# A change to a kernel

A Trainium2 kernel in raw Bass. Each change is traced through the code before it is run; then its result is given, and at the end why.

## The inputs

From the reference program:

~~~python
kernel_name = 'mk_recurrent_d2_jaxref_r8_34a7ce'
~~~

The reference program's inputs, by name, type and shape:

~~~text
L0_attn_x: float32 [4, 1024, 128]
L0_attn_k1: float32 [16, 128]
L0_attn_k2: float32 [16, 128]
L0_attn_k3: float32 [16, 128]
L0_attn_a1: float32 [16, 64, 1]
L0_attn_a2: float32 [16, 64, 1]
L0_attn_b1: float32 [16, 64, 1]
L0_attn_b2: float32 [16, 64, 1]
L0_attn_c: float32 [16, 64, 1]
L0_attn_value_weight: float32 [16, 128, 64]
L0_attn_output_weight: float32 [16, 128, 64]
L0_ffn_norm_w: float32 [128]
L0_ffn_w_macro: float32 [4, 128]
L0_ffn_w_micro: float32 [4, 2, 128]
L0_ffn_w1: float32 [8, 256, 128]
L0_ffn_w2: float32 [8, 128, 256]
L1_attn_rby: float32 [3]
L1_attn_Wq: float32 [128, 128]
L1_attn_bq: float32 [128]
L1_attn_Wk: float32 [128, 128]
L1_attn_bk: float32 [128]
L1_attn_Wv: float32 [128, 128]
L1_attn_bv: float32 [128]
L1_attn_Wo: float32 [128, 128]
L1_attn_bo: float32 [128]
L1_attn_ln_gamma: float32 [128]
L1_attn_ln_beta: float32 [128]
L1_ffn_wqkv: float32 [2, 128, 1536]
L1_ffn_q_scale: float32 [2, 64]
L1_ffn_k_scale: float32 [2, 64]
L1_ffn_wo: float32 [2, 512, 128]
L1_ffn_ln_g: float32 [2, 128]
L1_ffn_ln_b: float32 [2, 128]
L1_ffn_w1: float32 [2, 128, 682]
L1_ffn_b1: float32 [2, 682]
L1_ffn_w2: float32 [2, 341, 128]
L1_ffn_b2: float32 [2, 128]
~~~

## The kernel

This version passes the check below. Parts that the changes do not touch are left out, as marked.

~~~python
from contextlib import ExitStack
import numpy as np
import concourse.bass as bass
from concourse import mybir
from concourse.alu_op_type import AluOpType as ALU
ACT = mybir.ActivationFunctionType
F32 = mybir.dt.float32
BF16 = mybir.dt.bfloat16
I32 = mybir.dt.int32
AX = mybir.AxisListType.X
B, N, W = 4, 1024, 128
P = 128
T = N // P
HALF = 512
# ... lines 15 to 17 left out
CH = HA // P
E, F = 8, 256
NG, EPG = 4, 2
LOOPS = 2
# ... lines 22 to 30 stand in the diff
DEPTH = 2
HC = [(c, min(P, HID - c)) for c in range(0, HID, P)]
KEYS = 2 * WIN
TWO_PI = 2.0 * np.pi
# ... lines 35 to 39 left out
def build(nc, d, out):
    with ExitStack() as ctx:
        def sb(name, shape, dt=F32):
            return ctx.enter_context(nc.sbuf_tensor(name, shape, dt))
        def sem(name):
            return ctx.enter_context(nc.semaphore(name))
        PS = ctx.enter_context(nc.psum_tensor("PS", [P, 8, HALF], F32))
        def pair(i):
            return PS[:, i:i + 2, :].rearrange("p a n -> p (a n)")
# ... lines 49 to 51 left out
        ident, upper, last_row, ones = res["ident"], res["upper"], res["last_row"], res["ones"]
# ... lines 53 to 64 left out
        x_in = sb("x_in", [P, T, W])
        xf = sb("xf", [P, T, W])
        s_at = sb("s_at", [P, T, W])
        zz = sb("zz", [P, T, W])
        x1 = sb("x1", [P, T, W])
# ... lines 70 to 72 left out
        xa, s1 = s_at, zz
# ... lines 74 to 83 left out
        def take(shape, dt=F32, at=None):
            n = int(np.prod(shape))
            words = n if dt == F32 else (n + 1) // 2
            if at is None:
                at = used[0]
                used[0] += words
            assert at + words <= 22528, (shape, at, words)
            v = arena[:, at:at + words]
            if dt == BF16:
                v = v.bitcast(BF16)
            names = " ".join(f"d{i}" for i in range(len(shape)))
            return v.rearrange(f"p ({names}) -> p {names}", **{f"d{i}": s for i, s in enumerate(shape)})
        nrow = take([N])
        u_a = take([2, N])
        u_k = take([2, N])
        sinb = take([2, N])
        ang = take([T, W // 2])
        ang_k = take([T, W // 2])
# ... lines 102 to 107 stand in the diff
        rsum = take([T, H0])
        alpha = take([T, H0])
        den0 = take([T, H0])
# ... lines 111 to 118 left out
        hs = take([4, N])
# ... lines 120 to 129 left out
        sw = take([T])
        um = take([T, NG])
        ue = take([T, NG])
# ... lines 133 to 140 stand in the diff
        at = pb_at
        qkf = take([2, N], F32, at); at += 2 * N
        qkr = take([2, N], F32, at); at += 2 * N
        qk3 = take([2, 3, N], BF16, at)
# ... lines 145 to 167 stand in the diff
        vl = take([T, INNER])
        vz = take([T, INNER])
        ssq = take([T, 2 * HL])
# ... lines 171 to 175 left out
        after = used[0]
        pl = take([3, 2, 4, KEYS])
        pt = take([2, 2, 4, P])
        olT = x_in[:].rearrange("p (q c) n -> p q c n", c=4)
        part = [take([2 * INNER], F32, after + i * 2 * INNER) for i in range(4)]
        hT = take([N], F32, after + 4 * 2 * INNER)
        flat = [v[:].rearrange("p t w -> p (t w)") for v in (tmp, x_in, s_at, tmp2)]
        qk_a = part[0:2] + flat[0:2]
        qk_b = flat[2:4]
        qk_sq = part[2:4]
        used[0] = 4 * (WIN + N)
        gl = take([2, N])
# ... lines 188 to 194 stand in the diff
        cleared dve_step act_step arrive""".split()
# ... lines 196 to 202 stand in the diff
                n[0] += 1
# ... lines 204 to 211 stand in the diff
            eng.drain().then_inc(S["arrive"], 1)
            eng.wait_ge(go, b + 1)
        block = ctx.enter_context(nc.Block())
        @block.sync
        def _(sp):
            for name, _, _ in RESIDENT:
                sp.dma_start(res[name][:], d[name]).then_inc(S0["w_loaded"], 16)
# ... lines 219 to 224 stand in the diff
            with sp.Fori(0, B) as b:
                x_next = d["x"][bass.ds(b + 1, 1)].rearrange("a (t p) w -> p (a t) w", p=P)
                ob_ = out[bass.ds(b, 1)].rearrange("a (t p) w -> p (a t) w", p=P)
# ... lines 228 to 287 stand in the diff
                sp.wait_ge(S["xf"], (2 * DEPTH - 1) * T)
                sp.dma_start(x_in[:], x_next).then_inc(x_loaded, 16)
                sp.wait_ge(S["obuf"], 1)
                sp.dma_start(ob_, tmp2[:]).then_inc(out_done, 16)
                sp.wait_ge(S["arrive"], ENGINES)
                for n in names:
                    if n not in l0_names:
                        sp.sem_clear(S[n])
                sp.sem_inc(go, 1)
                sp.wait_ge(out_done, b * 16 + 16)
                sp.sem_inc(S["out_gone"], 1)
            sp.wait_ge(x_loaded, 16 * (B + 1))
        @block.gpsimd
        def _(pool):
            with pool.Fori(0, B) as b:
                for t in range(T):
# ... lines 304 to 309 stand in the diff
                        if l * E + e:
# ... lines 311 to 338 stand in the diff
                        if t < T:
                            v = qk_a[u % 4]
                            pool.wait_ge(S["rotb"], u + 1)
# ... lines 342 to 355 left out
                    pool.wait_ge(S["xf"], (2 * l + 1) * T)
                    pool.wait_ge(S["hT"], 4 * l + 4)
                    pool.tensor_tensor(tmp2[:], xf[:], bc(res["b2f"][:, l], [P, T, W], 1), ALU.add)\
# ... lines 359 to 361 left out
        def _(act):
            act.wait_ge(S0["dve0"], 1)
            for i in range(2):
                for c in range(CH):
                    n = i * CH + c
                    act.wait_ge(S0["u_ready"], n + 1)
                    if n >= 2:
                        act.wait_ge(S0["p_ps"], n - 1)
                    act.activation(sinb[:, n % 2], u_a[:, n % 2], ACT.Sin, scale=6.283185).then_inc(S0["sn"], 1)
            act.wait_ge(S0["u_ready"], 2 * CH + 1)
            act.activation(pe_tok.rearrange("p t (f s) -> p t f s", s=2)[:, :, :, 0], ang, ACT.Sin)\
                .then_inc(S0["act0"], 1)
            act.activation(pe_tok.rearrange("p t (f s) -> p t f s", s=2)[:, :, :, 1], ang_k, ACT.Sin)\
                .then_inc(S0["act0"], 1)
            act.wait_ge(S0["p_read2"], 1)
            act.activation(p2e[:], p2s, ACT.Exp).then_inc(S0["act0"], 1)
            act.wait_ge(S0["act0"], 3)
            with act.Fori(0, B) as b:
                link = stepper(act, S["act_step"])
                for i in range(2):
                    act.wait_ge(S["xnT_ps"], 4 * i + 4)
                    act.copy(xT[:, i * HALF:i * HALF + HALF], PS[:, 6 + i, :]).then_inc(S["xnT"], 1)
                act.wait_ge(S["clipped"], 1)
                act.activation(ex, cl, ACT.Exp).then_inc(S["ex"], 1)
                for t in range(T):
# ... lines 387 to 389 left out
                    act.copy(csb[:, t % 2], pair(4 + 2 * (t % 2))).then_inc(S["csb"], 1)
                for t in range(T):
# ... lines 392 to 394 left out
                    act.copy(oT[:, t % 2].rearrange("p c n -> p (c n)"), pair(2 * (t % 2))).then_inc(S["oT"], 1)
# ... lines 396 to 399 left out
                for l in range(LOOPS):
# ... lines 401 to 405 left out
                    act.activation(re, re, ACT.Exp).then_inc(S["rt_ex"], 1)
                    for c in range(FC):
# ... lines 408 to 411 left out
                        act.activation(hs[:, c % 4], pair(2 * (c % 2)), ACT.Silu).then_inc(S["hs"], 1)
                act.wait_ge(S["z"], LOOPS * E)
                act.activation(tmp[:], zz[:], ACT.Silu).then_inc(S["g0"], 1)
                for i in range(2):
                    act.wait_ge(S["xaT_ps"], 4 * i + 4)
                    act.copy(xT[:, i * HALF:i * HALF + HALF], PS[:, i, :]).then_inc(S["xaT"], 1)
                for qk in range(2):
                    act.wait_ge(S["q_ps" if qk == 0 else "k_ps"], 1)
                    if qk == 0:
                        act.activation(qkf[:, 0], pair(2), ACT.Identity, bias=bqc, scale=cq).then_inc(S["qkf"], 1)
                    else:
                        act.activation(qkf[:, 1], pair(4), ACT.Identity, bias=res["bk"][:, 0:1]).then_inc(S["qkf"], 1)
                for qk in range(2):
                    act.wait_ge(S["qkf"], qk + 1)
                    act.copy(qk3[:, qk, 0], qkf[:, qk]).then_inc(S["bf1"], 1)
                for qk in range(2):
# ... lines 428 to 452 stand in the diff
                            k, tt = u - 4, t - 4
                            act.wait_ge(S["kq_ps"], 2 * k + 1)
                            act.copy(qT[:, :, P * tt:P * tt + P], PS[:, 6, :].rearrange("p (c n) -> p c n", c=4))\
                                .then_inc(S["kq"], 1)
                            act.wait_ge(S["kq_ps"], 2 * k + 2)
                            act.copy(kT[:, :, WIN + P * tt:WIN + P * tt + P],
                                     PS[:, 7, :].rearrange("p (c n) -> p c n", c=4)).then_inc(S["kq"], 1)
                        if t < T:
# ... lines 461 to 463 left out
                            act.activation(qk_sq[u % 2], pair(2 * (t % 2)), ACT.Square).then_inc(S["sq"], 1)
                            act.copy(vl[:, t], PS[:, 4 + t % 2, :]).then_inc(S["vl"], 1)
# ... lines 466 to 469 left out
                    for u in range(T + 4):
# ... lines 471 to 489 left out
                        if 3 <= u <= T + 2:
# ... lines 491 to 494 left out
                            act.copy(olT[:, q % 2], PS[:, 6, :].rearrange("p (c n) -> p c n", c=4))\
                                .then_inc(S["olT"], 1)
                    for i in range(2):
                        act.wait_ge(S["hT_ps"], 16 * l + 8 + 4 * i + 4)
                        act.activation(xT[:, i * HALF:i * HALF + HALF], PS[:, 1 + i, :], ACT.Identity,
                                       bias=res["ln_b"][:, l:l + 1], scale=res["ln_g"][:, l:l + 1])\
                            .then_inc(S["hT"], 1)
                    for i, (c, m) in enumerate(HC):
# ... lines 503 to 507 left out
                                       bias=res["b1g"][0:m, l * 3 + i:l * 3 + i + 1]).then_inc(S["gl"], 1)
                act.wait_ge(S["xf"], 2 * T * DEPTH)
                act.activation(tmp[:], xf[:], ACT.Silu).then_inc(S["gfin"], 1)
# ... lines 511 to 520 stand in the diff
                ins.then_inc(S0["dve0"], 1)
                dve.wait_ge(S0["dve0"], k0[0])
            link(dve.tensor_copy(identb[:], ident[:]))
# ... lines 524 to 526 left out
            for i in range(2):
                for c in range(CH):
                    n = i * CH + c
                    if n >= 2:
                        dve.wait_ge(S0["sn"], n - 1)
                    a, o = pa[:, 2 * i, c:c + 1], pa[:, 2 * i + 1, c:c + 1]
                    link(dve.tensor_scalar(u_a[:, n % 2], nrow, a, o, ALU.mult, ALU.add))
                    link(dve.tensor_scalar(u_k[:, n % 2], u_a[:, n % 2], MAGIC, MAGIC, ALU.add, ALU.subtract))
                    dve.tensor_tensor(u_a[:, n % 2], u_a[:, n % 2], u_k[:, n % 2], ALU.subtract)\
                        .then_inc(S0["u_ready"], 1)
# ... lines 537 to 549 left out
            dve.tensor_scalar(ang_k, ang_k, float(np.pi / 2), None, ALU.add).then_inc(S0["u_ready"], 1)
# ... lines 551 to 571 left out
            dve.wait_ge(S0["p_ps"], 2 * CH)
            link(dve.tensor_copy(p1.rearrange("p t h -> p (t h)"), PS[:, 0, 0:T * H0]))
            dve.tensor_scalar(p2s.rearrange("p t h -> p (t h)"), PS[:, 1, 0:T * H0], 20.0, -20.0, ALU.min, ALU.max)\
                .then_inc(S0["p_read2"], 1)
            dve.wait_ge(S0["act0"], 3)
# ... lines 577 to 604 left out
            with dve.Fori(0, B) as b:
# ... lines 606 to 647 left out
                for l in range(LOOPS):
# ... lines 649 to 683 left out
                    link(dve.tensor_tensor(cmp2, cmp2, bc(res["before"][:], sq4, 1), ALU.mult))
# ... lines 685 to 699 left out
                    link(dve.tensor_tensor(comb[:, :, :, 1], selw, comb[:, :, :, 0], ALU.subtract))
                    for e in range(E):
# ... lines 702 to 705 left out
                        dve.tensor_tensor(ym[:, e % 2], pair(4 + 2 * (e % 2)).rearrange("p (t w) -> p t w", w=W),
# ... lines 707 to 710 left out
                    dve.tensor_tensor(zz[:], zz[:], ym[:, (E - 1) % 2], ALU.add).then_inc(S["z"], 1)
                dve.wait_ge(S["g0"], 1)
                link(dve.tensor_tensor(tmp[:], tmp[:], s_at[:], ALU.mult))
                dve.tensor_tensor(x1[:], x_in[:], tmp[:], ALU.add).then_inc(S["x1"], 1)
                dve.wait_ge(S["x1"], 1)
                layer_norm(x1, xn2, 1e-5, "xn2")
                dve.wait_ge(S["xn2"], T)
                dve.tensor_tensor(xa[:], xn2[:], pe_tok[:], ALU.add).then_inc(S["xa"], 1)
                for qk in range(2):
                    dve.wait_ge(S["bf1"], qk + 1)
# ... lines 721 to 727 stand in the diff
                        .then_inc(S["vaug"], 1)
# ... lines 729 to 757 stand in the diff
                        dve.wait_ge(S["hT_ps"], 16 * l + 4 * i + 4)
                        n = HALF - i
                        dve.tensor_copy(hT[64:P, HALF * i + 1:HALF * i + 1 + n], PS[64:P, 1 + i, 0:n])\
                            .then_inc(S["hT_late"], 1)
                shifted_half(0)
                dve.wait_ge(S["on_moved"], 128 * NGRP)
# ... lines 764 to 767 left out
                link(dve.tensor_tensor(tmp.rearrange("p t w -> p (t w)"), pair(6), xa.rearrange("p t w -> p (t w)"),
# ... lines 769 to 771 left out
                for l in range(DEPTH):
                    xs = xn2 if l == 0 else xf
# ... lines 774 to 793 left out
                    for t in range(T + 1):
# ... lines 795 to 797 left out
                        if t >= 1:
                            k = t - 1
                            dve.wait_ge(S["sq"], u)
                            dve.tensor_reduce(ssq[:, k], qk_sq[(u - 1) % 2].rearrange("p (h c) -> p h c", c=DL),
                                              AX, ALU.add).then_inc(S["ssq"], 1)
# ... lines 803 to 812 left out
                    def late_half(t):
                        dve.wait_ge(S["sh_ps"], l * T + t + 1)
                        dve.tensor_copy(tmp[:, t, 64:W], PS[:, 7, W:W + 64]).then_inc(S["hcp_v"], 1)
                        dve.wait_ge(S["xf"], 2 * T * l + t + 1)
                        dve.tensor_copy(tmp[:, t, 0:64], xf[:, t, 0:64]).then_inc(S["hcp_v"], 1)
# ... lines 818 to 820 left out
                    for u in range(T + 5):
# ... lines 822 to 837 left out
                        if u >= 5:
# ... lines 839 to 842 left out
                            dve.tensor_tensor(xf[:, t], xs[:, t], PS[:, 7, 0:W], ALU.add).then_inc(S["xf"], 1)
# ... lines 844 to 863 left out
                    for i in range(2):
# ... lines 865 to 867 left out
                        dve.tensor_tensor(o, v, PS[:, 7 if i == 0 else 0, :], ALU.add).then_inc(S["xf"], T // 2)
                    dve.wait_ge(S["xf"], 2 * T * (l + 1))
# ... lines 870 to 872 left out
                dve.tensor_tensor(tmp2[:], tmp[:], x1[:], ALU.add).then_inc(S["obuf"], 1)
                meet(dve, b)
        @block.tensor
        def _(pe):
            def mm(o, w, v, start=True, stop=True, **kw):
                return pe.matmul(o, w, v, start=start, stop=stop, **kw)
            pe.wait_ge(S0["w_loaded"], 16 * len(RESIDENT))
            for i in range(2):
                for c in range(CH):
                    n = i * CH + c
                    pe.wait_ge(S0["sn"], n + 1)
# ... lines 884 to 886 left out
                    ins.then_inc(S0["p_ps"], 1)
            pe.wait_ge(S0["p_read2"], 1)
# ... lines 889 to 894 left out
            with pe.Fori(0, B) as b:
# ... lines 896 to 912 left out
                mm(PS[:, 5, 0:T * H0], ones[:], rsum, start=False).then_inc(S["den_ps"], 1)
# ... lines 914 to 950 left out
                for l in range(LOOPS):
# ... lines 952 to 966 left out
                    def down(e):
# ... lines 968 to 973 left out
                        for t in range(T):
                            for i in range(2):
                                c = 2 * e + i
                                ins = mm(PS[:, 4 + 2 * (e % 2) + t // 4, W * (t % 4):W * (t % 4) + W],
# ... lines 978 to 986 left out
                pe.wait_ge(S["xa"], 1)
                transposes(xa, 0, None, "xaT_ps")
                pe.wait_ge(S["xaT"], 2)
                for i in range(2):
                    ins = mm(PS[:, 2 + i, :], res["wq"][:], xT[:, HALF * i:HALF * i + HALF])
                ins.then_inc(S["q_ps"], 1)
                for i in range(2):
                    ins = mm(PS[:, 4 + i, :], res["wk"][:], xT[:, HALF * i:HALF * i + HALF])
                ins.then_inc(S["k_ps"], 1)
                for t in range(T):
                    ins = mm(PS[:, 6 + t // 4, W * (t % 4):W * (t % 4) + W], xT[:, P * t:P * t + P], res["wv"][:])
# ... lines 998 to 1049 stand in the diff
                    for t in range(T):
                        ins = mm(PS[:, 6 + t // 4, W * (t % 4):W * (t % 4) + W], o_t[:, P * t:P * t + P], res["wo1"][:])
                    ins.then_inc(S["op_ps"], 1)
                for l in range(DEPTH):
                    xs = xn2 if l == 0 else xf
                    def shifted(t):
                        o = PS[:, 7, W:W + 64]
                        ins = mm(o, shift[:], xf[:, t, 64:W], stop=(t == 0))
                        if t:
                            ins = mm(o, shift_in[:], xf[:, t - 1, 64:W], start=False)
                        ins.then_inc(S["sh_ps"], 1)
                    if l:
                        pe.wait_ge(S["xf"], 2 * T * l)
                    else:
                        pe.wait_ge(S["xn2"], T)
                    transposes(xs, 1, None, "hT_ps")
# ... lines 1066 to 1072 stand in the diff
                            pe.wait_ge(S["vl"], u - 1)
                        w = res["wqkv"][:, l]
                        for i, bank in enumerate((2 * (t % 2), 2 * (t % 2) + 1, 4 + t % 2)):
                            ins = mm(PS[:, bank, :], hT[:, P * t:P * t + P], w[:, HALF * i:HALF * i + HALF])
                        ins.then_inc(S["qkv_ps"], 1)
                    def kq(t):
                        u = l * T + t
                        for i in range(2):
# ... lines 1081 to 1083 left out
                            for c in range(4):
                                ins = pe.transpose(PS[:, 6 + i, P * c:P * c + P],
                                                   qk_a[u % 4][:, HALF * i + P * c:HALF * i + P * c + P], ident[:])
                            ins.then_inc(S["kq_ps"], 1)
                    def scores(t):
# ... lines 1089 to 1091 left out
                        for r in range(2):
                            for b2 in range(2):
                                mm(PS[64 * b2:64 * b2 + 64, 2 * (n % 2) + r, :].rearrange("p (c k) -> p c k", k=KEYS),
                                   identb[64 * r:64 * r + 64, 64 * r:64 * r + 64],
                                   bc(band[64 * r:64 * r + 64, 0 if t == 0 else 1, b2], [64, 4, KEYS], 1), stop=False,
                                   tile_position=(64 * r, 64 * b2))
                        for c in range(4):
                            for r in range(2):
                                rows = slice(64 * r, 64 * r + 64)
# ... lines 1101 to 1119 left out
                    for u in range(T + 5):
# ... lines 1121 to 1148 left out
                        if 4 <= u <= T + 3:
# ... lines 1150 to 1152 left out
                            pe.wait_ge(S["xf"], 2 * T * l + t)
# ... lines 1154 to 1161 left out
                    pe.wait_ge(S["xf"], (2 * l + 1) * T)
# ... lines 1163 to 1166 left out
                    def second(k):
                        pe.wait_ge(S["hg"], 3 * l + k + 1)
                        c, m = HC[k]
                        for t in range(T):
                            ins = mm(PS[:, 7 if t < 4 else 0, W * (t % 4):W * (t % 4) + W], hg[0:m, k, P * t:P * t + P],
                                     res["wf2"][0:m, l, k], start=(k == 0 and t % 4 == 0), stop=(k == 2),
                                     skip_group_check=True)
# ... lines 1174 to 1237 left out
def layouts(i):
    f = np.float32
    def rows(v):
# ... lines 1241 to 1268 left out
    r["qk_scale"] = rows(np.stack([qs, np.roll(qs, DL // 2, -1)], 2))
# ... lines 1270 to 1275 left out
    for n, lo in (("b1a", 0), ("b1g", HID)):
        v = np.zeros((DEPTH, 3 * P), f)
        v[:, :HID] = a["L1_ffn_b1"][:, lo:lo + HID]
        r[n] = v.reshape(DEPTH * 3, P).T
    r["b2f"] = rows(a["L1_ffn_b2"])
    return {k: np.ascontiguousarray(v) for k, v in r.items()}
def kernel(**inputs):
    import concourse.bacc as _bacc
    from concourse.bass_utils import run_bass_kernel_spmd as _run
    nc = _bacc.Bacc("TRN2", target_bir_lowering=False, num_devices=1)
    arrays, d = {}, {}
    for name, v in {**constants(), **layouts(inputs)}.items():
# ... lines 1288 to 1295 stand in the diff
    return r.results[0]["out_x"]
~~~

## The check

Each version is built for the chip and then run in the instruction-level simulator with its race detector on. The run must end, and the outputs must be finite and agree with the reference within bounds. A version can fail by a data race, a semaphore race, a deadlock, NaN or inf, wrong values, a read of memory that it has not written, or a refusal by the build. The simulator fills memory that was never written with NaN and refuses most reads of bytes that still belong to an earlier tile.

## Change 1, to the kernel above

~~~diff
--- before.py
+++ after.py
@@ -22,9 +22,15 @@
 FC = E * F // P
 H1, DK = 16, 8
 GH, NGRP = 4, 4
-PARTS_W = 8
-KM = 96
-MROW = 96
+PARTS_W = 6
+Q_STACK = (0, 0, 0, 1, 1, 2)
+K_STACK = ((0, 3), (3, 2), (5, 1))
+STACK = DK * 6
+PIECES_M = 2
+HALVES = 2 * NGRP
+UNITS = HALVES * T
+MPH = 32
+AHEAD = MPH + 12
 HL, DL, WIN = 8, 64, 64
 INNER = HL * DL
 HID = W * 4 * 2 // 3
@@ -102,6 +108,7 @@
         rot_src = take([T, 4, DL])
         p2s = take([T, H0])
         band_f = take([2, 2, KEYS])
+        one_f = take([2, N], BF16)
         used[0] = 0
         cl = take([T, 48])
         ex = take([T, 48])
@@ -133,8 +140,8 @@
         first = take([T, NG])
         comb = take([T, NG, EPG])
         used[0] = 0
-        QS = take([2, GH, N], BF16)
-        KS = take([2, GH, N], BF16)
+        QS = take([NGRP, 2, N], BF16)
+        KS = take([NGRP, 2, N], BF16)
         vaug = take([T, H1, 32])
         pb_at = used[0]
         pb = take([8, N])
@@ -145,23 +152,9 @@
         on = tmp[:].rearrange("p t w -> p (t w)")
         den_t = tmp2[:].rearrange("p t w -> p (t w)")
         o_t = xT[:]
-        mxp = take([2, GH, T, 2])
-        mneg = take([2, GH * T])
-        mrs = take([2, P])
-        msp = take([2, 3, P], BF16)
-        ks3 = take([2, N], BF16)
-        q3a, q3b, k3a = [v[:].rearrange("p t w -> p (t w)").bitcast(BF16).rearrange("p (h n) -> p h n", n=N)
-                         for v in (x_in, xf, zz)]
-        Q_PIECES = [[QS[:, 0]], [QS[:, 1]], [q3a, q3b]]
-        K_PIECES = [[KS[:, 0]], [KS[:, 1]], [k3a, ks3]]
-        def slot(g):
-            return g % 3
-        def stacked(pieces, g, j):
-            ps = pieces[slot(g)]
-            per = GH // len(ps)
-            return ps[j // per][:, j % per]
-        def row_loads(g):
-            return sum(len(Q_PIECES[slot(k)]) for k in range(g + 1))
+        mxp = take([2, GH, T // 2, 2])
+        mneg = take([2, MPH // 2])
+        msp = take([2, PIECES_M, P], BF16)
         used[0] = 0
         kT = take([4, WIN + N])
         qT = take([4, N])
@@ -188,7 +181,7 @@
         hg = take([3, N])
         names = """out_gone xnT_ps xnT lg clipped ex rs den_ps ab v_ps cv u cum_ps csb t1 o oT_ps oT s_ps s
         xr xrT_ps xrT rt rt_read rt_in rt_ex up_ps hs y ym z g0 x1 xn2
-        xa xaT_ps xaT q_ps k_ps v1_ps qkf bf1 r1 bf2 bf3 vaug scr_w qs_loaded0 qs_loaded1 qs_loaded2 qs_loaded3 mx_ps mx mneg mT_ps m_read msp m_scr m_row
+        xa xaT_ps xaT q_ps k_ps v1_ps qkf bf1 r1 bf2 bf3 vaug scr_w qs_loaded0 qs_loaded1 qs_loaded2 qs_loaded3 mx_ps mx mneg mT_ps msp m_scr m_row
         st_ps p pv on on_moved otn xab op_ps x2 s1
         sh_ps hcp_v hT_ps hT hT_late qkv_ps sq rotb rqe qkr kq_ps kq vl s_lps ml p_exp pn ssq ssq_ok rq0 rot vz pt_ps pt o_lps olT ol_ps xf
         ffn_tile g_ps a_ps gl hg y2_ps xb gfin obuf
@@ -196,7 +189,7 @@
         l0_names = names[1:names.index("x1")]
         S = {n: sem(n) for n in names}
         go, x_loaded, out_done, xn_tiles = sem("go"), sem("x_loaded"), sem("out_done"), sem("xn_tiles")
-        S0 = {n: sem(n) for n in "w_loaded k_loaded dve0 act0 u_ready sn p_ps p_read2".split()}
+        S0 = {n: sem(n) for n in "w_loaded k_loaded one_set one_w dve0 act0 u_ready sn p_ps p_read2".split()}
         def stepper(eng, s):
             n = [0]
             def link(ins):
@@ -204,8 +197,17 @@
                 ins.then_inc(s, 1)
                 eng.wait_ge(s, n[0])
             return link
-        def max_bank(g, n):
-            return n % 8 if g == 0 else 6 + n % 2
+        ring = []
+        for h in range(HALVES):
+            for n in range(MPH):
+                ring.append(("mx", h, n))
+                if n == 1 and 2 <= h:
+                    ring.append(("mT", h - 1, 0))
+            if h == 0 or h == HALVES - 1:
+                ring.append(("mT", h, 0))
+        ring_at = {v: i for i, v in enumerate(ring)}
+        def ring_bank(kind, h, n):
+            return 5 + ring_at[kind, h, n] % 3
         def bc(v, shape, axis):
             return v.unsqueeze(axis).broadcast_to(shape)
         def meet(eng, b):
@@ -219,6 +221,9 @@
             sp.dma_start(nrow, d["nrow"]).then_inc(S0["k_loaded"], 16)
             sp.dma_start(rot_src, d["rot_src"]).then_inc(S0["k_loaded"], 16)
             sp.dma_start(band_f, d["band"]).then_inc(S0["k_loaded"], 16)
+            sp.wait_ge(S0["one_set"], 1)
+            sp.dma_start(d["scr_1"], one_f[0:PIECES_M]).then_inc(S0["one_w"], 16)
+            sp.wait_ge(S0["one_w"], 16)
             scr_q, scr_k, scr_m = d["scr_q"], d["scr_k"], d["scr_m"]
             sp.dma_start(x_in[:], d["x"][0].rearrange("(t p) w -> p t w", p=P)).then_inc(x_loaded, 16)
             sp.sem_inc(S["out_gone"], 1)
@@ -228,60 +233,56 @@
                 for qk in range(2):
                     for i in range(3):
                         sp.wait_ge(S["bf%d" % (i + 1)], qk + 1)
-                        for k in range(i, 3 if qk == 0 else 5, 3):
-                            sp.dma_start((scr_k if qk else scr_q)[:, k], qk3[:, qk, i, :]).then_inc(S["scr_w"], 16)
+                        sp.dma_start((scr_k if qk else scr_q)[:, i], qk3[:, qk, i, :]).then_inc(S["scr_w"], 16)
                 sp.wait_ge(S["scr_w"], 16 * PARTS_W)
                 def load_group(g):
-                    if g >= 3:
-                        sp.wait_ge(S["on"], g - 2)
-                    for qk, pieces in ((0, Q_PIECES[slot(g)]), (1, K_PIECES[slot(g)])):
-                        per = GH // len(pieces)
-                        for n, dst in enumerate(pieces):
-                            h = GH * g + per * n
-                            for i in range(3):
-                                src = scr_k[h:h + per, i:i + 3] if qk else scr_q[h:h + per]
-                                v = src.rearrange("h i c n -> (i c) h n")
-                                sp.dma_start(dst[3 * DK * i:3 * DK * (i + 1)], v)\
+                    for r in range(2):
+                        heads_q = scr_q[GH * g:GH * g + GH].rearrange("(s r) i c n -> r i c s n", r=2)[r]
+                        heads_k = scr_k[GH * g:GH * g + GH].rearrange("(s r) i c n -> r i c s n", r=2)[r]
+                        for i, piece in enumerate(Q_STACK):
+                            sp.dma_start(QS[64 * r + DK * i:64 * r + DK * i + DK, g], heads_q[piece])\
+                                .then_inc(S["qs_loaded%d" % g], 16)
+                        i = 0
+                        for row, count in K_STACK:
+                            for piece in range(count):
+                                sp.dma_start(KS[64 * r + DK * i:64 * r + DK * i + DK, g], heads_k[piece])\
                                     .then_inc(S["qs_loaded%d" % g], 16)
-                def load_max(g):
-                    sp.wait_ge(S["msp"], g + 1)
-                    sp.dma_start(scr_m[g % 2].rearrange("i (r c) -> r i c", c=P), msp[0:GH * T, g % 2])\
+                                i += 1
+                        sp.dma_start(KS[64 * r + STACK:64 * r + STACK + PIECES_M, g],
+                                     d["scr_1"].rearrange("i (s n) -> i s n", n=N)).then_inc(S["qs_loaded%d" % g], 16)
+                def load_max(h):
+                    g, hq = h // 2, h % 2
+                    sp.wait_ge(S["msp"], h + 1)
+                    if h >= 2:
+                        sp.wait_ge(S["m_row"], 32 * h)
+                    sp.dma_start(scr_m[h % 2].rearrange("i (r c) -> r i c", c=P), msp[0:MPH // 2, h % 2])\
                         .then_inc(S["m_scr"], 16)
-                    sp.wait_ge(S["m_scr"], 16 * (g + 1))
-                    pieces = Q_PIECES[slot(g)]
-                    per = GH // len(pieces)
-                    for n, dst in enumerate(pieces):
-                        sp.dma_start(dst[MROW:MROW + 3],
-                                     scr_m[g % 2, :, per * N * n:per * N * (n + 1)].rearrange("i (h n) -> i h n", n=N))\
-                            .then_inc(S["m_row"], 16)
+                    sp.wait_ge(S["m_scr"], 16 * (h + 1))
+                    rows = scr_m[h % 2].rearrange("i (s r n) -> r i s n", r=2, n=HALF)
+                    for r in range(2):
+                        sp.dma_start(QS[64 * r + STACK:64 * r + STACK + PIECES_M, g, :, HALF * hq:HALF * hq + HALF],
+                                     rows[r]).then_inc(S["m_row"], 16)
                 def move_out(g):
-                    sp.wait_ge(S["on"], g + 1)
+                    sp.wait_ge(S["on"], 2 * g + 2)
                     for j in range(GH):
                         h = GH * g + j
                         sp.dma_start(o_t[DK * h:DK * h + DK], on[32 * j:32 * j + DK]).then_inc(S["on_moved"], 16)
                         sp.dma_start(den_t[DK * h:DK * h + DK], on[32 * j + DK:32 * j + 2 * DK])\
                             .then_inc(S["on_moved"], 16)
-                sp.wait_ge(S["cleared"], 3)
-                load_group(0)
-                load_group(1)
-                sp.wait_ge(S["cleared"], 10)
-                load_group(2)
-                load_max(0)
-                load_max(1)
-                move_out(0)
-                load_group(3)
-                load_max(2)
-                move_out(1)
-                load_max(3)
-                move_out(2)
-                move_out(3)
+                for g in range(NGRP):
+                    load_group(g)
+                for h in range(HALVES):
+                    load_max(h)
+                    if h >= 3 and h % 2 == 1:
+                        move_out((h - 3) // 2)
+                move_out(NGRP - 1)
                 for n in l0_names:
                     sp.sem_clear(S[n])
                 for l in range(DEPTH):
                     for t in range(T):
                         sp.wait_ge(S["vl"], l * T + t + 1)
                         if l == 0 and t == 0:
-                            sp.wait_ge(S["cleared"], 12)
+                            sp.wait_ge(S["cleared"], 3)
                         sp.dma_start(vz[0:64, t], vl[0:64, t]).then_inc(S["vz"], 16)
                         if t < T - 1:
                             sp.dma_start(vz[64:P, t + 1], vl[64:P, t]).then_inc(S["vz"], 16)
@@ -304,6 +305,8 @@
                     pool.wait_ge(S["t1"], t + 1)
                     pool.wait_ge(S["u"], t + 1)
                     pool.tensor_tensor(o_all[:, t], o_all[:, t], ub[:, t % 2], ALU.add).then_inc(S["o"], 1)
+                pool.wait_ge(S["s"], T)
+                pool.memset(vaug[:, :, :, DK:32], 1.0).then_inc(S["cleared"], 1)
                 for l in range(LOOPS):
                     for e in range(E - 1):
                         pool.wait_ge(S["ym"], l * E + e + 1)
@@ -311,28 +314,13 @@
                             pool.wait_ge(S["z"], l * E + e)
                         src = xn if l == 0 and e == 0 else zz
                         pool.tensor_tensor(zz[:], src[:], ym[:, e % 2], ALU.add).then_inc(S["z"], 1)
-                pool.wait_ge(S["x1"], 1)
-                pool.memset(QS[64:P], 0.0).then_inc(S["cleared"], 1)
-                pool.wait_ge(S["cleared"], 1)
-                pool.memset(KS[64:96], 0.0).then_inc(S["cleared"], 1)
-                pool.wait_ge(S["cleared"], 2)
-                pool.memset(KS[96:P], 1.0).then_inc(S["cleared"], 1)
-                pool.wait_ge(S["cleared"], 3)
-                pool.memset(vaug[:, :, :, DK:32], 1.0).then_inc(S["cleared"], 1)
-                pool.wait_ge(S["cleared"], 4)
-                cleared = 4
-                for v, lo, hi, value in ((q3a, 64, P, 0.0), (q3b, 64, P, 0.0), (k3a, 64, 96, 0.0), (k3a, 96, P, 1.0),
-                                         (ks3, 64, 96, 0.0), (ks3, 96, P, 1.0)):
-                    pool.memset(v[lo:hi], value).then_inc(S["cleared"], 1)
-                    cleared += 1
-                    pool.wait_ge(S["cleared"], cleared)
                 pool.wait_ge(S["xaT_ps"], T)
                 pool.tensor_tensor(xa[:], xa[:], bc(res["bo"][:], [P, T, W], 1), ALU.add).then_inc(S["xab"], 1)
-                pool.wait_ge(S["on"], NGRP)
+                pool.wait_ge(S["on"], HALVES)
                 pool.memset(kT[:, :, 0:WIN], 0.0).then_inc(S["cleared"], 1)
-                pool.wait_ge(S["cleared"], 11)
+                pool.wait_ge(S["cleared"], 2)
                 pool.memset(vz[64:P, 0], 0.0).then_inc(S["cleared"], 1)
-                pool.wait_ge(S["cleared"], 12)
+                pool.wait_ge(S["cleared"], 3)
                 for l in range(DEPTH):
                     for t in range(T + 2):
                         u = l * T + t
@@ -428,25 +416,25 @@
                     act.wait_ge(S["r1"], qk + 1)
                     act.copy(qk3[:, qk, 1], qkr[:, qk]).then_inc(S["bf2"], 1)
                 act.wait_ge(S["scr_w"], 16 * PARTS_W)
-                for q in range(NGRP * T + 1):
-                    for n in range(GH * q, GH * (q + 1)):
-                        if q < NGRP * T:
-                            act.wait_ge(S["st_ps"], n + 1)
-                            if n >= 8:
-                                act.wait_ge(S["pv"], n // GH - 1)
-                            act.activation(pb[:, n % 8], pair(2 * (n % 2)), ACT.Exp).then_inc(S["p"], 1)
-                    if q and q % T == 0:
-                        g = q // T - 1
-                        act.wait_ge(S["pv"], q)
-                        if g:
+                for n in range(2 * UNITS + 3):
+                    if n < 2 * UNITS:
+                        act.wait_ge(S["st_ps"], n + 1)
+                        if n >= 8:
+                            act.wait_ge(S["pv"], n // 2 - 3)
+                        act.activation(pb[:, n % 8], pair(2 * (n % 2)), ACT.Exp).then_inc(S["p"], 1)
+                    if n >= 16 and n % 16 == 2:
+                        h = n // 16 - 1
+                        g, hq = h // 2, h % 2
+                        act.wait_ge(S["pv"], T * (h + 1))
+                        if g and hq == 0:
                             act.wait_ge(S["on_moved"], 128 * g)
-                        act.copy(on, pair(4)).then_inc(S["on"], 1)
+                        act.copy(on[:, HALF * hq:HALF * hq + HALF], PS[:, 4, :]).then_inc(S["on"], 1)
                 for l in range(DEPTH):
                     for i in range(2):
                         act.wait_ge(S["hT_ps"], 16 * l + 4 * i + 4)
                         act.copy(hT[0:64, i * HALF:i * HALF + HALF], PS[0:64, 1 + i, :]).then_inc(S["hT"], 1)
                     if l == 0:
-                        act.wait_ge(S["cleared"], 12)
+                        act.wait_ge(S["cleared"], 3)
                     for t in range(T + 4):
                         u = l * T + t
                         if t >= 4:
@@ -511,10 +499,12 @@
                 meet(act, b)
         @block.vector
         def _(dve):
+            dve.memset(one_f, 1.0).then_inc(S0["one_set"], 1)
             dve.memset(sc[:], 0.0).then_inc(S0["dve0"], 1)
             dve.wait_ge(S0["dve0"], 1)
             dve.wait_ge(S0["w_loaded"], 16 * len(RESIDENT))
             dve.wait_ge(S0["k_loaded"], 48)
+            dve.wait_ge(S0["one_w"], 16)
             k0 = [1]
             def link(ins):
                 k0[0] += 1
@@ -721,7 +711,7 @@
                     dve.tensor_tensor(qkr[:, qk], qkf[:, qk], qk3[:, qk, 0], ALU.subtract).then_inc(S["r1"], 1)
                 for i in range(2):
                     dve.wait_ge(S["v1_ps"], 1)
-                    dve.wait_ge(S["cleared"], 4)
+                    dve.wait_ge(S["cleared"], 1)
                     dve.tensor_tensor(vaug[:, 4 * i:4 * i + 4, :, 0:DK],
                                       PS[:, 6 + i, :].rearrange("p (t h c) -> p t h c", t=4, c=DK),
                                       bc(res["bv"].rearrange("p (h c) -> p h c", c=DK), [P, 4, H1, DK], 1), ALU.add)\
@@ -729,29 +719,31 @@
                 for qk in range(2):
                     dve.wait_ge(S["bf2"], qk + 1)
                     dve.tensor_tensor(qk3[:, qk, 2], qkr[:, qk], qk3[:, qk, 1], ALU.subtract).then_inc(S["bf3"], 1)
-                for g in range(NGRP):
-                    for n in range(GH * T * 2):
-                        j, t, hf = n // (2 * T), n // 2 % T, n % 2
-                        dve.wait_ge(S["mx_ps"], g * 64 + n + 1)
-                        dve.tensor_reduce(mxp[:, g % 2, j, t, hf:hf + 1], PS[:, max_bank(g, n), :], AX, ALU.max)\
+                def max_rows(h):
+                    rows = slice(0, MPH // 2)
+                    dve.wait_ge(S["mT_ps"], h + 1)
+                    if h >= 2:
+                        dve.wait_ge(S["m_scr"], 16 * (h - 1))
+                    m_ps = PS[rows, ring_bank("mT", h, 0), 0:P]
+                    link(dve.tensor_copy(msp[rows, h % 2, 0], m_ps))
+                    dve.tensor_tensor(msp[rows, h % 2, 1], m_ps, msp[rows, h % 2, 0], ALU.subtract)\
+                        .then_inc(S["msp"], 1)
+                for h in range(HALVES):
+                    for n in range(MPH):
+                        t, j, hf = n // 8, n // 2 % 4, n % 2
+                        dve.wait_ge(S["mx_ps"], h * MPH + n + 1)
+                        dve.tensor_reduce(mxp[:, h % 2, j, t, hf:hf + 1], PS[:, ring_bank("mx", h, n), :], AX, ALU.max)\
                             .then_inc(S["mx"], 1)
-                    dve.wait_ge(S["mx"], (g + 1) * 64)
-                    link(dve.tensor_reduce(mneg[:, g % 2], mxp[:, g % 2].rearrange("p j t f -> p (j t) f"),
+                        if n == 3 and h >= 2:
+                            max_rows(h - 1)
+                    dve.wait_ge(S["mx"], (h + 1) * MPH)
+                    link(dve.tensor_reduce(mneg[:, h % 2], mxp[:, h % 2].rearrange("p j t f -> p (j t) f"),
                                            AX, ALU.max))
-                    dve.tensor_scalar(mneg[:, g % 2], mneg[:, g % 2], -1.0, None, ALU.mult).then_inc(S["mneg"], 1)
-                    dve.wait_ge(S["mT_ps"], g + 1)
-                    if g >= 2:
-                        dve.wait_ge(S["m_scr"], 16 * (g - 1))
-                    rows = slice(0, GH * T)
-                    dve.tensor_copy(mrs[rows, 0], PS[rows, 6, 0:P]).then_inc(S["m_read"], 1)
-                    dve.wait_ge(S["m_read"], g + 1)
-                    link(dve.tensor_copy(msp[rows, g % 2, 0], mrs[rows, 0]))
-                    link(dve.tensor_tensor(mrs[rows, 1], mrs[rows, 0], msp[rows, g % 2, 0], ALU.subtract))
-                    link(dve.tensor_copy(msp[rows, g % 2, 1], mrs[rows, 1]))
-                    dve.tensor_tensor(msp[rows, g % 2, 2], mrs[rows, 1], msp[rows, g % 2, 1], ALU.subtract)\
-                        .then_inc(S["msp"], 1)
-                dve.wait_ge(S["msp"], NGRP)
-                dve.wait_ge(S["on"], NGRP)
+                    dve.tensor_scalar(mneg[:, h % 2], mneg[:, h % 2], -1.0, None, ALU.mult).then_inc(S["mneg"], 1)
+                    if h == 0 or h == HALVES - 1:
+                        max_rows(h)
+                dve.wait_ge(S["msp"], HALVES)
+                dve.wait_ge(S["on"], HALVES)
                 def shifted_half(l):
                     dve.memset(hT[64:P, 0:1], 0.0).then_inc(S["hT_late"], 1)
                     for i in range(2):
@@ -998,52 +990,64 @@
                 ins.then_inc(S["v1_ps"], 1)
                 pe.wait_ge(S["vaug"], 2)
                 pe.wait_ge(S["qkf"], 2)
+                def ring_free(i):
+                    if i >= 3:
+                        kind, h, n = ring[i - 3]
+                        if kind == "mx":
+                            pe.wait_ge(S["mx"], MPH * h + n + 1)
+                        else:
+                            pe.wait_ge(S["msp"], h + 1)
                 def maxima(lo, hi):
-                    for m in range(lo, hi):
-                        g, n = m // 64, m % 64
-                        j, t, hf = n // (2 * T), n // 2 % T, n % 2
-                        if n == 0:
-                            pe.wait_ge(S["qs_loaded%d" % g], 16 * 6 * len(Q_PIECES[slot(g)]))
-                            if g:
-                                pe.wait_ge(S["m_read"], g)
-                        if n >= (2 if g else 8):
-                            pe.wait_ge(S["mx"], m - (1 if g else 7))
-                        mm(PS[:, max_bank(g, n), :], stacked(Q_PIECES, g, j)[0:KM, P * t:P * t + P],
-                           stacked(K_PIECES, g, j)[0:KM, HALF * hf:HALF * hf + HALF]).then_inc(S["mx_ps"], 1)
-                        if n == 63:
-                            pe.wait_ge(S["mx"], m + 1)
-                            pe.wait_ge(S["mneg"], g + 1)
-                            pe.transpose(PS[0:GH * T, 6, 0:P], mneg[:, g % 2], ident[:]).then_inc(S["mT_ps"], 1)
-                ahead = 64 + 12
-                maxima(0, ahead)
-                for q in range(NGRP * T + 1):
-                    if q < NGRP * T and q % T == 0:
-                        pe.wait_ge(S["m_row"], 16 * row_loads(q // T))
-                    for j in range(GH):
-                        n = GH * q + j
-                        if q < NGRP * T:
-                            g, kt = q // T, q % T
-                            m = ahead + 2 * n
-                            maxima(min(m, 64 * NGRP), min(m + 1, 64 * NGRP))
-                            if n >= 2:
-                                pe.wait_ge(S["p"], n - 1)
-                            for i in range(2):
-                                ins = mm(PS[:, 2 * (n % 2) + i, :], stacked(K_PIECES, g, j)[:, P * kt:P * kt + P],
-                                         stacked(Q_PIECES, g, j)[:, HALF * i:HALF * i + HALF])
-                            ins.then_inc(S["st_ps"], 1)
-                            maxima(min(m + 1, 64 * NGRP), min(m + 2, 64 * NGRP))
-                        if q and j % 2 == 1:
-                            g, k, i = (q - 1) // T, (q - 1) % T, j // 2
-                            if i == 0:
-                                pe.wait_ge(S["p"], GH * q)
-                            if k == 0 and g:
-                                pe.wait_ge(S["on"], g)
-                            for h in range(GH):
-                                ins = mm(PS[32 * h:32 * h + 32, 4 + i, :], vaug[:, k, GH * g + h],
-                                         pb[:, (GH * (q - 1) + h) % 8, HALF * i:HALF * i + HALF],
-                                         start=(k == 0), stop=(k == T - 1), tile_position=(0, 32 * h))
-                            if i == 1:
-                                ins.then_inc(S["pv"], 1)
+                    for m in range(lo, min(hi, MPH * HALVES)):
+                        h, n = m // MPH, m % MPH
+                        g, hq = h // 2, h % 2
+                        t, j, hf = n // 8, n // 2 % 4, n % 2
+                        if n == 0 and hq == 0:
+                            pe.wait_ge(S["qs_loaded%d" % g], 16 * 2 * (6 + 6 + 1))
+                        ring_free(ring_at["mx", h, n])
+                        rows = slice(64 * (j % 2), 64 * (j % 2) + STACK)
+                        q0 = HALF * hq + P * t
+                        mm(PS[:, ring_bank("mx", h, n), :], QS[rows, g, j // 2, q0:q0 + P],
+                           KS[rows, g, j // 2, HALF * hf:HALF * hf + HALF], tile_position=(64 * (j % 2), 0))\
+                            .then_inc(S["mx_ps"], 1)
+                        for k in (h - 1, h):
+                            if ring_at.get(("mT", k, 0)) == ring_at["mx", h, n] + 1:
+                                ring_free(ring_at["mT", k, 0])
+                                pe.wait_ge(S["mneg"], k + 1)
+                                pe.transpose(PS[0:MPH // 2, ring_bank("mT", k, 0), 0:P], mneg[:, k % 2], ident[:])\
+                                    .then_inc(S["mT_ps"], 1)
+                maxima(0, AHEAD)
+                for n in range(2 * UNITS + 3):
+                    if n < 2 * UNITS:
+                        u, st = n // 2, n % 2
+                        h, kt = u // T, u % T
+                        g, hq = h // 2, h % 2
+                        maxima(AHEAD + 2 * n, AHEAD + 2 * n + 1)
+                        if n % 16 == 0:
+                            pe.wait_ge(S["m_row"], 32 * (h + 1))
+                        if n >= 2:
+                            pe.wait_ge(S["p"], n - 1)
+                        for r in range(2):
+                            rows = slice(64 * r, 64 * r + STACK + PIECES_M)
+                            ins = mm(PS[:, 2 * (n % 2) + r, :], KS[rows, g, st, P * kt:P * kt + P],
+                                     QS[rows, g, st, HALF * hq:HALF * hq + HALF], tile_position=(64 * r, 0))
+                        ins.then_inc(S["st_ps"], 1)
+                        maxima(AHEAD + 2 * n + 1, AHEAD + 2 * n + 2)
+                    if n >= 3:
+                        u, i = (n - 3) // 2, (n - 3) % 2
+                        h, k = u // T, u % T
+                        if i == 0:
+                            pe.wait_ge(S["p"], 2 * u + 2)
+                        if k == 0 and i == 0 and h:
+                            pe.wait_ge(S["on"], h)
+                        for j in range(GH):
+                            c = HALF * (j % 2) + HALF // 2 * i
+                            ins = mm(PS[32 * j:32 * j + 32, 4, HALF // 2 * i:HALF // 2 * i + HALF // 2],
+                                     vaug[:, k, GH * (h // 2) + j], pb[:, (2 * u + j // 2) % 8, c:c + HALF // 2],
+                                     start=(k == 0 and i == 0), stop=(k == T - 1), tile_position=(0, 32 * j),
+                                     skip_group_check=True)
+                        if i == 1:
+                            ins.then_inc(S["pv"], 1)
                 pe.wait_ge(S["p"], NGRP * T * GH)
                 def out_products():
                     pe.wait_ge(S["otn"], 1)
@@ -1066,7 +1070,7 @@
                     pe.wait_ge(S["hT"], 4 * l + 2)
                     pe.wait_ge(S["hT_late"], 3 * l + 3)
                     if l == 0:
-                        pe.wait_ge(S["on"], NGRP)
+                        pe.wait_ge(S["on"], HALVES)
                     def qkv(t):
                         u = l * T + t
                         if t >= 2:
@@ -1288,8 +1292,9 @@
         arrays[f"in_{name}"] = v
         d[name] = nc.dram_tensor(f"in_{name}", v.shape, mybir.dt.from_np(v.dtype), kind="ExternalInput").ap()
     d["scr_q"] = nc.dram_tensor("scr_q", (H1, 3, DK, N), BF16, kind="Internal").ap()
-    d["scr_k"] = nc.dram_tensor("scr_k", (H1, 5, DK, N), BF16, kind="Internal").ap()
-    d["scr_m"] = nc.dram_tensor("scr_m", (2, 3, GH * N), BF16, kind="Internal").ap()
+    d["scr_k"] = nc.dram_tensor("scr_k", (H1, 3, DK, N), BF16, kind="Internal").ap()
+    d["scr_m"] = nc.dram_tensor("scr_m", (2, PIECES_M, GH * HALF), BF16, kind="Internal").ap()
+    d["scr_1"] = nc.dram_tensor("scr_1", (PIECES_M, 2 * N), BF16, kind="Internal").ap()
     out = nc.dram_tensor("out_x", (B, N, W), F32, kind="ExternalOutput").ap()
     build(nc, d, out)
     r = _run(nc, [arrays], core_ids=[0])
~~~

### Trace

1. Inventory, in diff order.
 - Constants: PARTS_W 6, STACK 48, PIECES_M 2, HALVES 8, UNITS 64, MPH 32, AHEAD 44.
 - Arena and views: `one_f` is new; QS/KS become [4,2,N]; mxp, mneg and msp are reshaped; mrs and ks3 go, and so do q3a, q3b and k3a, which were views of x_in, xf and zz.
 - Semaphores: `m_read` goes; `one_set` and `one_w` come.
 - A ring over PSUM banks 5 to 7 replaces `max_bank`.
 - SP: scr_1 write, scr_w count, load_group, load_max, move_out.
 - Pool: the vaug memset moves before the experts; the QS/KS memsets go; `cleared` ends at 3.
 - ACT: exp loop, and `on` copied by halves from bank 4.
 - DVE: `one_f` memset, `max_rows`, maxima by halves.
 - PE: row-tiled maxima and scores; the value product accumulates in bank 4.
 - DRAM: scr_k, scr_m, scr_1.

2. Stacked rows. `Q_STACK` gives Q pieces 0,0,0,1,1,2. The K loop gives 0,1,2,0,1,0. The six products are q0k0, q0k1, q0k2, q1k0, q1k1, q2k0, in 6*8 = 48 rows. A load's source is `(s r) i c n -> r i c s n`, then [r] and [piece], so [8,2,1024], matching `QS[8 rows, g]`. Head j=2s+r sits at partition 64r, slot s; PE reads `64*(j%2)` and `j//2`. They agree.

3. Are unwritten rows read, now that the memsets are gone? Maxima read 48 rows. Scores read 48+2: K rows 48 and 49 come from scr_1, Q rows 48 and 49 from `load_max`. Rows 50 to 63 are never operands. `qs_loaded` gets 2*(6+6+1)*16 = 416, and PE waits for exactly that at n==0, hq==0. The first score waits `m_row` 32, and PE passed the full load count earlier. Closed.

4. scr_1. DVE memsets `one_f`, increments one_set; SP waits 1, writes, waits one_w 16 and only later loads from scr_1. DVE waits one_w before its other prologue arena work, which protects the source from its later writes. With the 1024 added words the prologue's takes total 11904, under the 22528 that `take` asserts. Element counts match: 2*2*1024 against 2*2048.

5. QS and KS occupy 4096 words each, as before: 0 to 8191. vaug is 8192 to 12287, pb 12288 to 20479. SP loads QS after `scr_w` 96: six DMAs, each behind bf1/bf2/bf3. Those follow `z` 16, x1 and xa, so expert buffers are finished. ACT also waits scr_w before exp overwrites qkf, qkr and qk3. Closed.

6. Does the earlier vaug memset hit live expert data? Pool waits `s` T, then writes words in 8192 to 12287 while `hs` and router buffers are in use. The offsets of `hs` and its neighbours depend on left-out lines. No printed line shows an overlap, and none excludes it. DVE's vaug write waits `cleared` 1, so the consumer side is ordered. This remains open only at the unseen offsets.

7. Ring. Order: mx(0,0..31), mT0, mx(1,0..31), mx(2,0), mx(2,1), mT1, and so on; the end is mx(7,31), mT7. First trips use banks 5, 6, 7; trip 3 waits `mx` 1. Those banks earlier held K and V results, and PE waits qkf 2 and vaug 2. Half 0: mT0 waits mneg 1, which DVE gives after 32 maxima. Could half 2 lock? With mx(2,0) at p, mT1 is p+2, mx(2,2) is p+3 and mx(2,3) is p+4, needing mx(2,0) and mx(2,1) respectively. DVE consumes n=0..3 and then runs max_rows(1), whose input is already issued; mx(2,4) then waits msp 2. No cycle. Half 7 runs max_rows(6) at n=3 and max_rows(7) last, matching the ring and msp 8.

8. Bank safety. Different row tiles must not write one PSUM bank together, as the Trainium skill states under PSUM bank collisions. Maxima reuse a bank only after DVE's reader increment. Scores put row tile r in bank 2*(n%2)+r, and reuse waits p n-1. Bank 4 receives full-row products in four different quadrants.

9. Bank 4 accumulation. `start` is true only for k==0, i==0. By the skill's PSUM page that clears the whole bank in that quadrant, so i=1 at k=0 finds clear bits and overwrites, later k adds. M is 32, so all partitions are written. For half h>0 the first product waits `on` h. Clearing once per half is sound.

10. pb slots. Exp n writes slot n%8; its last reader is unit n//2-4, and the wait pv n//2-3 covers it. PE finishes unit u at iteration 2u+4, so exp 8 needs iteration 4: no cycle. ACT copies halves at n=18, 34, ..., 130, with pv 8, ..., 64; the loop ends at 130. Product columns `512*(j%2)+256*i` match pair's r halves.

11. Max rows. mneg index is 4j+t, 16 rows. scr_m view `(r c)` places it at 512j+128t; the load view `(s r n)` recovers j=2s+r. The destination [2,2,512] agrees. msp slot reuse waits m_scr 16(h-1), and scr_m reuse waits m_row 32h. In max_rows the subtract takes one PSUM and one SBUF input, after a link wait that covers the copy into msp. Two bf16 pieces of the shift suffice, since one shift applies to all keys of a query and cancels in normalization.

12. Can another load's increments meet `m_row` 32? load_max(1) lacks an m_row wait. It needs msp 2, hence mT1 after mx(2,1), index 65; PE has issued only through index 44 when it waits for 32. PE must pass that wait first. Generally index 32h+65 is later than 32h+44. Closed by msp.

13. Can move_out stall the pipeline? ACT at n=50 needs on_moved 128. SP issues move_out(0) after load_max(3), needing mT3 after index 129, issued near n=43, and max_rows(3) after index 131 at n=43. `on` 2 came at n=34. Last case: ACT n=114 needs 384; load_max(7) needs index 255, issued at n=105. Each move has 8 DMAs, giving 128. No cycle.

14. Tail and clears. `cleared` runs 1,2,3, with consumers at 1 and 3. PE's final p wait is 4*8*4 = 128 = 2*UNITS. Pool's new wait on `s` precedes its `cleared` increment, which gates vaug and thus all later work, so SP's clear of l0 names follows it. DRAM reuse in the next batch follows PE's m_row 256 and `arrive`.

15. Weighing. No visible line gives a fault. The riskiest new access is the early vaug memset; its reader side is closed by `dve.wait_ge(S["cleared"], 1)`, while its overlap with expert buffers rests on unseen offsets. The forecast is a pass, with a race on that region as the leading alternative.

Verdict before the run: it passes the check (chance of passing: 75 in 100).

### Result

The version passed the check. It also gave the right result on a Trainium2 chip.

## Why change 1 passed

A near version deadlocked:

~~~text
DeadlockException: Deadlock detected!
simulate(): machine quiescent with 54 timeline(s) still parked — deadlock:
  core 0 I-227: parked on SemWait { wait: SyncWait { sync_type: semaphore, id: 156, ant_name: Some("msp"), wait_mode: sem_ge_imm, wait_value: Some(2), wait_reg: None }, receive_overhead_ns: 0 }
  core 0 I-2563: parked on SemWait { wait: SyncWait { sync_type: semaphore, id: 152, ant_name: Some("mx_ps"), wait_mode: sem_ge_imm, wait_value: Some(69), wait_reg: None }, receive_overhead_ns: 7 }
[cut]
~~~

From that version to this one:

~~~diff
--- before.py
+++ after.py
@@ -735,5 +735,5 @@
                         dve.tensor_reduce(mxp[:, h % 2, j, t, hf:hf + 1], PS[:, ring_bank("mx", h, n), :], AX, ALU.max)\
                             .then_inc(S["mx"], 1)
-                        if n == 4 and h >= 2:
+                        if n == 3 and h >= 2:
                             max_rows(h - 1)
                     dve.wait_ge(S["mx"], (h + 1) * MPH)
~~~

The tightest place is the three-bank ring shared by the maxima and the transposed maxima. Before each ring entry i, `ring_free` waits for the DVE to finish with entry i-3. For half 2 the entries are mx(2,0) 65, mx(2,1) 66, mT1 67, mx(2,2) 68, mx(2,3) 69, mx(2,4) 70. Entry 70 therefore waits for entry 67, through `pe.wait_ge(S["msp"], h + 1)`, which is msp 2. That increment comes from `max_rows(1)`.

The line `if n == 3 and h >= 2:` places `max_rows(1)` after the reduction of mx(2,3), whose bank needs only mx(2,1). The DVE can then read mT1 and raise msp before it asks for mx(2,4).

In the near version `n == 4` put it one reduction later. The DVE first waited for mx_ps 2*32 + 5 = 69, the increment of mx(2,4), while the PE waited for msp 2 before issuing that product. The message shows both values, on I-2563 and I-227. It prints no engines. In the code only the DVE waits for `mx_ps`, but `msp` 2 is awaited both by the PE's `ring_free` and by the SP's `load_max(1)`, so I-227 may be either; both need the same missing increment from `max_rows(1)`.

The deciding rule comes from the code: the DVE must release mT(h-1) before it waits for the product that reuses that bank. The message fits it, and moving the call one reduction earlier removed the deadlock.

The trace in hindsight. Step 7 decided it: it placed mx(2,4) behind msp 2 and `max_rows(1)` before it, the pair the near run breaks. Step 12 has one false generality, "Generally index 32h+65": at h=6 this gives 257, but `load_max(7)` needs only index 255, since mT7 follows mx(7,31). That is still later than 32*6+44 = 236, so its conclusion holds. Step 15 called the early vaug memset the "riskiest new access"; the near run shows the ring order one position from deadlock. Step 6 rested on left-out arena offsets. The pass reports no race at the memset, and the chip run gave the right result.

To carry over. When two kinds of result share a small PSUM ring and the reader handles one of them late, number the ring entries and check that the reader frees each bank before it waits for the entry that reuses it.
